# Synchronisation of the GpSimd staging of V in the narrow cross-attention stage

A Trainium2 kernel in raw Bass, reviewed for correctness before it was run.

## The reference

~~~python
import numpy as np
import jax
import jax.numpy as jnp
def _softmax(x, axis=-1):
    return jax.nn.softmax(x, axis=axis)
def _gelu(x):
    return jax.nn.gelu(x, approximate=True)
def _silu(x):
    return jax.nn.silu(x)
def _sigmoid(x):
    return jax.nn.sigmoid(x)
def _layernorm(x, axis=-1, eps=1e-05):
    m = jnp.mean(x, axis=axis, keepdims=True)
    v = jnp.var(x, axis=axis, keepdims=True)
    return (x - m) / jnp.sqrt(v + eps)
def _scatter_add(tgt, idx, src, axis=0):
    return tgt.at[idx].add(src)
def _segment_sum(src, seg, n):
    return jax.ops.segment_sum(src, seg, n)
kernel_name = 'mk_flamingo_gated_d2_seqx_r8_6dcc77'
def setup_inputs(seed: int=0):
    np.random.seed(seed)
    _w = jnp.asarray
    def _rec_inputs():
        import jax
        import jax.numpy as jnp
        _rk = jax.random.key(seed)
        x = -0.000125 + 0.9999 * jax.random.normal(jax.random.fold_in(_rk, 1), (8, 256, 128), jnp.float32)
        _lenS = 256 - jax.random.randint(jax.random.fold_in(_rk, 7), (8,), 0, max(1, 256 // 4) + 1, jnp.int32)
        _lenS2 = 1601 - jax.random.randint(jax.random.fold_in(_rk, 8), (8,), 0, max(1, 1601 // 4) + 1, jnp.int32)
        _ctx_768P = jax.random.normal(jax.random.fold_in(_rk, 11), (8, 16, 96), jnp.float32)
        _ctx_768c = jax.random.dirichlet(jax.random.fold_in(_rk, 511), 0.3 * jnp.ones((16,), jnp.float32), (8, 1601))
        _ctx_768t = jnp.einsum('bsk,bkd->bsd', _ctx_768c, _ctx_768P)
        _ctx_768t = _ctx_768t * jax.lax.rsqrt(jnp.mean(jnp.square(_ctx_768t)) + 1e-12) * 0.953939
        ctx_768 = 0.00272024 + 0.999456 * (_ctx_768t + 0.3 * jax.random.normal(jax.random.fold_in(_rk, 611), (8, 1601, 96), jnp.float32))
        _g = jax.random.normal(jax.random.fold_in(_rk, 9001), (2, 2), jnp.float32)
        _g = jnp.sign(_g) * jnp.maximum(jnp.abs(_g), 1.0) + (_g == 0) * 1.0
        g_xattn = _g[0]
        g_ffn = _g[1]
        return (x, ctx_768, g_xattn, g_ffn)
    x, ctx_768, g_xattn, g_ffn = _rec_inputs()
    def _L0_xattn_setup():
        import jax, jax.numpy as jnp
        import numpy as np
        B, N, M = (8, 512, 77)
        Q_DIM, CTX_DIM = (128, 96)
        H, D = (16, 64)
        INNER = H * D
        key = jax.random.key(seed)
        ks = jax.random.split(key, 7)
        x = jax.random.normal(ks[0], (B, N, Q_DIM), dtype=jnp.float32)
        context = jax.random.normal(ks[1], (B, M, CTX_DIM), dtype=jnp.float32)
        Wq = jax.random.normal(ks[2], (Q_DIM, INNER), dtype=jnp.float32) * Q_DIM ** (-0.5)
        Wk = jax.random.normal(ks[3], (CTX_DIM, INNER), dtype=jnp.float32) * CTX_DIM ** (-0.5)
        Wv = jax.random.normal(ks[4], (CTX_DIM, INNER), dtype=jnp.float32) * CTX_DIM ** (-0.5)
        Wo = jax.random.normal(ks[5], (INNER, Q_DIM), dtype=jnp.float32) * INNER ** (-0.5)
        bo = jax.random.normal(ks[6], (Q_DIM,), dtype=jnp.float32) * 0.01
        return {'x': x, 'context': context, 'Wq': Wq, 'Wk': Wk, 'Wv': Wv, 'Wo': Wo, 'bo': bo}
    _L0_xattn_all = _L0_xattn_setup()
    _L0_xattn_in = {k: v for k, v in _L0_xattn_all.items() if k in ('Wq', 'Wk', 'Wv', 'Wo', 'bo')}
    del _L0_xattn_all
    def _L0_ffn_setup():
        import jax, jax.numpy as jnp
        import numpy as np
        NQ, NK, H, DH = (128, 64, 8, 64)
        key = jax.random.key(seed)
        ks = jax.random.split(key, 8)
        b, n, d, g = (4, 512, 128, 4)
        di = H * DH
        s = lambda fan: 1.0 / np.sqrt(fan)
        return {'x': jax.random.normal(ks[0], (b, n, d), jnp.float32), 'w_qr': jax.random.normal(ks[1], (g, d), jnp.float32) * s(d), 'w_kvr': jax.random.normal(ks[2], (g, d), jnp.float32) * s(d), 'w_q': jax.random.normal(ks[3], (g, di, d), jnp.float32) * s(d), 'w_kv': jax.random.normal(ks[4], (g, 2 * di, d), jnp.float32) * s(d), 'w_out': jax.random.normal(ks[5], (g, d, di), jnp.float32) * s(di), 'null_kv': jax.random.normal(ks[6], (2, g, H, 1, DH), jnp.float32), 'null_token': jax.random.normal(ks[7], (1, 1, d), jnp.float32)}
    _L0_ffn_all = _L0_ffn_setup()
    _L0_ffn_in = {k: v for k, v in _L0_ffn_all.items() if k in ('w_qr', 'w_kvr', 'w_q', 'w_kv', 'w_out', 'null_kv', 'null_token')}
    del _L0_ffn_all
    def _L1_xattn_setup():
        import jax, jax.numpy as jnp
        import numpy as np
        N_HEADS = 16
        key = jax.random.key(seed)
        ks = jax.random.split(key, 8)
        b, l, m = (8, 128, 128)
        d_embed, d_cross = (128, 96)
        s_q = 1.0 / np.sqrt(d_embed)
        s_kv = 1.0 / np.sqrt(d_cross)
        return {'x': jax.random.normal(ks[0], (b, l, d_embed), jnp.float32), 'y': jax.random.normal(ks[1], (b, m, d_cross), jnp.float32), 'Wq': jax.random.normal(ks[2], (d_embed, d_embed), jnp.float32) * s_q, 'bq': jax.random.normal(ks[3], (d_embed,), jnp.float32) * 0.01, 'Wkv': jax.random.normal(ks[4], (2 * d_embed, d_cross), jnp.float32) * s_kv, 'bkv': jax.random.normal(ks[5], (2 * d_embed,), jnp.float32) * 0.01, 'Wo': jax.random.normal(ks[6], (d_embed, d_embed), jnp.float32) * s_q, 'bo': jax.random.normal(ks[7], (d_embed,), jnp.float32) * 0.01}
    _L1_xattn_all = _L1_xattn_setup()
    _L1_xattn_in = {k: v for k, v in _L1_xattn_all.items() if k in ('Wq', 'bq', 'Wkv', 'bkv', 'Wo', 'bo')}
    del _L1_xattn_all
    def _L1_ffn_setup():
        import jax, jax.numpy as jnp
        import numpy as np
        D = 128
        E = 12
        HS = 2 * D
        HR = 3 * D
        TAU = 1.5
        def _geglu(h):
            a, g = jnp.split(h, 2, axis=-1)
            return a * jax.nn.gelu(g, approximate=False)
        key = jax.random.key(seed)
        ks = jax.random.split(key, 12)
        def xavier(k, shape):
            fan_in, fan_out = (shape[-2], shape[-1])
            lim = jnp.sqrt(6.0 / (fan_in + fan_out))
            return jax.random.uniform(k, shape, jnp.float32, -lim, lim)
        x = jax.random.normal(ks[0], (2, 128, D), jnp.float32)
        Ws1 = xavier(ks[1], (D, 2 * HS))
        bs1 = jnp.zeros((2 * HS,), jnp.float32)
        Ws2 = xavier(ks[2], (HS, D))
        bs2 = jnp.zeros((D,), jnp.float32)
        We1 = xavier(ks[3], (E, D, 2 * HR))
        be1 = jnp.zeros((E, 2 * HR), jnp.float32)
        We2 = xavier(ks[4], (E, HR, D))
        be2 = jnp.zeros((E, D), jnp.float32)
        Wr = xavier(ks[5], (D, E))
        br = jnp.zeros((E,), jnp.float32)
        return {'x': x, 'Ws1': Ws1, 'bs1': bs1, 'Ws2': Ws2, 'bs2': bs2, 'We1': We1, 'be1': be1, 'We2': We2, 'be2': be2, 'Wr': Wr, 'br': br}
    _L1_ffn_all = _L1_ffn_setup()
    _L1_ffn_in = {k: v for k, v in _L1_ffn_all.items() if k in ('Ws1', 'bs1', 'Ws2', 'bs2', 'We1', 'be1', 'We2', 'be2', 'Wr', 'br')}
    del _L1_ffn_all
    return {'x': x, 'ctx_768': ctx_768, 'g_xattn': g_xattn, 'g_ffn': g_ffn, 'L0_xattn_Wq': _L0_xattn_in['Wq'], 'L0_xattn_Wk': _L0_xattn_in['Wk'], 'L0_xattn_Wv': _L0_xattn_in['Wv'], 'L0_xattn_Wo': _L0_xattn_in['Wo'], 'L0_xattn_bo': _L0_xattn_in['bo'], 'L0_ffn_w_qr': _L0_ffn_in['w_qr'], 'L0_ffn_w_kvr': _L0_ffn_in['w_kvr'], 'L0_ffn_w_q': _L0_ffn_in['w_q'], 'L0_ffn_w_kv': _L0_ffn_in['w_kv'], 'L0_ffn_w_out': _L0_ffn_in['w_out'], 'L0_ffn_null_kv': _L0_ffn_in['null_kv'], 'L0_ffn_null_token': _L0_ffn_in['null_token'], 'L1_xattn_Wq': _L1_xattn_in['Wq'], 'L1_xattn_bq': _L1_xattn_in['bq'], 'L1_xattn_Wkv': _L1_xattn_in['Wkv'], 'L1_xattn_bkv': _L1_xattn_in['bkv'], 'L1_xattn_Wo': _L1_xattn_in['Wo'], 'L1_xattn_bo': _L1_xattn_in['bo'], 'L1_ffn_Ws1': _L1_ffn_in['Ws1'], 'L1_ffn_bs1': _L1_ffn_in['bs1'], 'L1_ffn_Ws2': _L1_ffn_in['Ws2'], 'L1_ffn_bs2': _L1_ffn_in['bs2'], 'L1_ffn_We1': _L1_ffn_in['We1'], 'L1_ffn_be1': _L1_ffn_in['be1'], 'L1_ffn_We2': _L1_ffn_in['We2'], 'L1_ffn_be2': _L1_ffn_in['be2'], 'L1_ffn_Wr': _L1_ffn_in['Wr'], 'L1_ffn_br': _L1_ffn_in['br']}
def reference(x, ctx_768, g_xattn, g_ffn, L0_xattn_Wq, L0_xattn_Wk, L0_xattn_Wv, L0_xattn_Wo, L0_xattn_bo, L0_ffn_w_qr, L0_ffn_w_kvr, L0_ffn_w_q, L0_ffn_w_kv, L0_ffn_w_out, L0_ffn_null_kv, L0_ffn_null_token, L1_xattn_Wq, L1_xattn_bq, L1_xattn_Wkv, L1_xattn_bkv, L1_xattn_Wo, L1_xattn_bo, L1_ffn_Ws1, L1_ffn_bs1, L1_ffn_Ws2, L1_ffn_bs2, L1_ffn_We1, L1_ffn_be1, L1_ffn_We2, L1_ffn_be2, L1_ffn_Wr, L1_ffn_br):
    import jax
    import jax.numpy as jnp
    def _L0_xattn_ref(x, context, Wq, Wk, Wv, Wo, bo):
        import jax, jax.numpy as jnp
        import numpy as np
        B, N, M = (8, 512, 77)
        Q_DIM, CTX_DIM = (128, 96)
        H, D = (16, 64)
        INNER = H * D
        scale = D ** (-0.5)
        def heads(t):
            b, s, _ = t.shape
            return t.reshape(b, s, H, D).transpose(0, 2, 1, 3)
        q = heads(x @ Wq)
        k = heads(context @ Wk)
        v = heads(context @ Wv)
        scores = jnp.einsum('bhid,bhjd->bhij', q, k) * scale
        attn = jax.nn.softmax(scores, axis=-1)
        out = jnp.einsum('bhij,bhjd->bhid', attn, v)
        out = out.transpose(0, 2, 1, 3).reshape(x.shape[0], x.shape[1], INNER)
        return out @ Wo + bo
    def _L0_ffn_ref(x, w_qr, w_kvr, w_q, w_kv, w_out, null_kv, null_token):
        import jax, jax.numpy as jnp
        import numpy as np
        NQ, NK, H, DH = (128, 64, 8, 64)
        b, n, d = x.shape
        g = w_qr.shape[0]
        bidx = jnp.arange(b)[:, None, None]
        q_logits = jnp.einsum('bnd,gd->bgn', x, w_qr)
        q_top, q_idx = jax.lax.top_k(q_logits, NQ)
        q_scores = jax.nn.sigmoid(q_top)[..., None]
        queries = x[bidx, q_idx]
        kv_logits = jnp.einsum('bnd,gd->bgn', x, w_kvr)
        kv_top, kv_idx = jax.lax.top_k(kv_logits, NK)
        kv_scores = jax.nn.sigmoid(kv_top)[:, :, None, :, None]
        key_values = x[bidx, kv_idx]
        q = jnp.einsum('bgnd,ged->bgne', queries, w_q)
        kv = jnp.einsum('bgnd,ged->bgne', key_values, w_kv)
        k, v = jnp.split(kv, 2, axis=-1)
        heads = lambda t: t.reshape(b, g, -1, H, DH).transpose(0, 1, 3, 2, 4)
        q, k, v = (heads(q), heads(k), heads(v))
        v = v * kv_scores
        nk = jnp.broadcast_to(null_kv[0][None], (b, g, H, 1, DH))
        nv = jnp.broadcast_to(null_kv[1][None], (b, g, H, 1, DH))
        k = jnp.concatenate([nk, k], axis=-2)
        v = jnp.concatenate([nv, v], axis=-2)
        attn = jax.nn.softmax(jnp.einsum('bghid,bghjd->bghij', q, k) * DH ** (-0.5), axis=-1)
        o = jnp.einsum('bghij,bghjd->bghid', attn, v)
        o = o.transpose(0, 1, 3, 2, 4).reshape(b, g, NQ, H * DH)
        o = jnp.einsum('bgne,gde->bgnd', o, w_out)
        o = o * q_scores
        flat_idx = q_idx.reshape(b, g * NQ)
        flat_o = o.reshape(b, g * NQ, d)
        b2 = jnp.arange(b)[:, None]
        summed = jnp.zeros_like(x).at[b2, flat_idx].add(flat_o)
        counts = jnp.zeros((b, n), x.dtype).at[b2, flat_idx].add(1.0)[..., None]
        meaned = summed / jnp.clip(counts, 1e-05)
        return jnp.where(counts > 0, meaned, null_token)
    def _L1_xattn_ref(x, y, Wq, bq, Wkv, bkv, Wo, bo):
        import jax, jax.numpy as jnp
        import numpy as np
        N_HEADS = 16
        b, l, d = x.shape
        m = y.shape[1]
        h = N_HEADS
        dh = d // h
        q = (jnp.einsum('bld,ed->ble', x, Wq) + bq).reshape(b, l, h, dh)
        kv = (jnp.einsum('bmc,ec->bme', y, Wkv) + bkv).reshape(b, m, h, 2 * dh)
        k, v = (kv[..., :dh], kv[..., dh:])
        scale = 1.0 / jnp.sqrt(jnp.asarray(dh, x.dtype))
        att = jax.nn.softmax(jnp.einsum('blhd,bmhd->blmh', q, k) * scale, axis=2)
        out = jnp.einsum('blmh,bmhd->blhd', att, v).reshape(b, l, d)
        return jnp.einsum('bld,ed->ble', out, Wo) + bo
    def _L1_ffn_ref(x, Ws1, bs1, Ws2, bs2, We1, be1, We2, be2, Wr, br):
        import jax, jax.numpy as jnp
        import numpy as np
        D = 128
        E = 12
        HS = 2 * D
        HR = 3 * D
        TAU = 1.5
        def _geglu(h):
            a, g = jnp.split(h, 2, axis=-1)
            return a * jax.nn.gelu(g, approximate=False)
        B, T, Dm = x.shape
        xf = x.reshape(-1, Dm)
        ys = _geglu(xf @ Ws1 + bs1) @ Ws2 + bs2
        logits = (xf @ Wr + br) / TAU
        top_val, top_idx = jax.lax.top_k(logits, 2)
        top_w = jax.nn.softmax(top_val, axis=-1)
        onehot = jax.nn.one_hot(top_idx, E, dtype=x.dtype)
        w = jnp.einsum('nke,nk->ne', onehot, top_w)
        h = jnp.einsum('nd,edh->enh', xf, We1) + be1[:, None, :]
        act = _geglu(h)
        yE = jnp.einsum('enh,ehd->end', act, We2) + be2[:, None, :]
        yr = jnp.einsum('end,ne->nd', yE, w)
        return (ys + yr).reshape(B, T, Dm)
    x = x + jnp.tanh(g_xattn[0]) * _L0_xattn_ref(_layernorm(x, axis=-1), ctx_768, L0_xattn_Wq, L0_xattn_Wk, L0_xattn_Wv, L0_xattn_Wo, L0_xattn_bo)
    x = x + jnp.tanh(g_ffn[0]) * _L0_ffn_ref(_layernorm(x, axis=-1), L0_ffn_w_qr, L0_ffn_w_kvr, L0_ffn_w_q, L0_ffn_w_kv, L0_ffn_w_out, L0_ffn_null_kv, L0_ffn_null_token)
    x = x + jnp.tanh(g_xattn[1]) * _L1_xattn_ref(_layernorm(x, axis=-1), ctx_768, L1_xattn_Wq, L1_xattn_bq, L1_xattn_Wkv, L1_xattn_bkv, L1_xattn_Wo, L1_xattn_bo)
    x = x + jnp.tanh(g_ffn[1]) * _L1_ffn_ref(_layernorm(x, axis=-1), L1_ffn_Ws1, L1_ffn_bs1, L1_ffn_Ws2, L1_ffn_bs2, L1_ffn_We1, L1_ffn_be1, L1_ffn_We2, L1_ffn_be2, L1_ffn_Wr, L1_ffn_br)
    return x
_drawn_inputs = setup_inputs
def setup_inputs(seed=0):
    import zlib
    import numpy as np
    out = dict(_drawn_inputs(seed))
    spreads = {'g_ffn': (-1.0, 0.6),
     'L1_ffn_bs1': (0.0, 0.1),
     'L1_ffn_bs2': (0.0, 0.1),
     'L1_ffn_be1': (0.0, 0.296),
     'L1_ffn_be2': (0.0, 0.1),
     'L1_ffn_br': (0.0, 0.282)}
    factors = {'L0_xattn_bo': 3.7,
     'L0_ffn_null_kv': 4.596,
     'L1_xattn_bq': 25.601,
     'L1_xattn_bkv': 4.556,
     'L1_xattn_bo': 4.507}
    for name, (base, spread) in spreads.items():
        noise = np.random.default_rng([zlib.crc32(name.encode()), seed]).standard_normal(out[name].shape)
        drawn = base * np.exp(spread * noise) if base else spread * noise
        out[name] = jnp.asarray(drawn.astype(out[name].dtype))
    for name, factor in factors.items():
        out[name] = (out[name] * factor).astype(out[name].dtype)
    return out
~~~

## The kernel before

This version passed the check below.

Parts that the change does not touch are left out, as marked.

~~~python
from contextlib import ExitStack
import concourse.bass as bass
from concourse import mybir
P = 128
F32 = mybir.dt.float32
F16 = mybir.dt.float16
ALU = mybir.AluOpType
ACT = mybir.ActivationFunctionType
AX_X = mybir.AxisListType.X
NB, S, D = 8, 256, 128
NT = NB * S // P
TB = S // P
C, T = 96, 1601
C1 = C + 1
H = 16
NP = H // 2
KT = (T + P - 1) // P
KLAST = T - (KT - 1) * P
E0 = 64
EPS = 1e-5
SPLIT = 64.0
UNSPLIT = 1.0 / (SPLIT * SPLIT)
CHUNK = [(0, 401), (401, 400), (801, 400), (1201, 400)]
NC = len(CHUNK)
UNITS = H * TB
# ... lines 26 to 34 left out
class Pool_:
    def __init__(self, nc, ctx, tag):
        self.nc, self.ctx, self.tag = nc, ctx, tag
    def sb(self, name, shape, dt=F32):
        return self.ctx.enter_context(self.nc.sbuf_tensor(f"{self.tag}_{name}", shape, dt))
    def ps(self, name, shape, dt=F32):
        return self.ctx.enter_context(self.nc.psum_tensor(f"{self.tag}_{name}", shape, dt))
    def sem(self, name):
        return self.ctx.enter_context(self.nc.semaphore(f"{self.tag}_{name}"))
# ... lines 44 to 94 left out
def wide_setup(nc, A, wide_M, wide_VO, gate):
    HB = 4
# ... lines 97 to 135 left out
RING = 3
PRING = 4
PAIR = 2 * S
# ... lines 139 to 159 left out
def wide_attention(nc, A, x, xnT, wide_M, wide_VO, bias, ident):
    MAXIMA = 2 * TB * NC
    FIRST = NP + NP * MAXIMA + 1
    BATCH = NP + NP * MAXIMA + 1 + TB * NP
# ... lines 164 to 441 left out
G, NQ, NK, HR, E = 4, 128, 64, 8, 64
KK = NK + 1
CH = HR * E // P
def routed_attention(nc, A, x, xn, xnT, null, gate, ident):
    with ExitStack() as ctx:
# ... lines 447 to 473 left out
        V = m.sb("V", [KK, 2, HR * E])
# ... lines 475 to 480 left out
        PT = m.sb("PT", [KK, 2, CH, S])
# ... lines 482 to 531 left out
        with nc.Block() as block:
# ... lines 533 to 713 left out
            def _(dve):
                FIRST_STEPS = 13
                BATCH_STEPS = G * (2 * TB + FIRST_STEPS + 4) + 4 + 2 * TB
# ... lines 717 to 741 left out
                    dve.wait_ge(exk_done, s + 1)
                    c.step(dve.tensor_scalar(exk[:, par:par + 1], exk[:, par:par + 1], 1.0, None, ALU.add))
                    dve.reciprocal(kvs[:, par:par + 1], exk[:, par:par + 1]).then_inc(kvs_done, 1)
                def null_key(b, g, par):
                    s = b * G + g
                    dve.wait_ge(k_kept, s + 1)
                    dve.wait_ge(v_kept, s + 1)
                    dve.tensor_copy(V[NK:KK, par, :], nv[NK:KK, g, :])
                    dve.tensor_copy(kT[:, par, :, NK:KK], nk[:, g, :, None]).then_inc(null_in, 1)
                def first():
                    c = Chain(dve, own)
                    dve.wait_ge(const, 3)
                    dve.wait_ge(w_in, 16 * 7)
                    route(c, 0, 0, 0)
                    weigh(c, 0, 0, 0)
                    null_key(0, 0, 0)
                    assert c.n == FIRST_STEPS, c.n
                def step(b, g, has_next):
                    s = b * G + g
                    par = g % 2
                    nb, ng = following(b, g)
                    if g == 0:
                        step.chain = Chain(dve, own, FIRST_STEPS + BATCH_STEPS * b)
                    c = step.chain
                    for i in range(TB):
                        dve.wait_ge(s_full, TB * s + i + 1)
                        v = pS[:, :, 0:CH * KK].rearrange("p e (c k) -> p e c k", c=CH)
                        c.step(dve.tensor_reduce(m8[:, i], v, AX_X, ALU.max))
                        dve.tensor_tensor(Pr[:, i], v, m8[:, i, :, :, None].to_broadcast([P, 2, CH, KK]),
                                          ALU.subtract).then_inc(s_kept, 1)
                    if has_next:
                        route(c, nb, ng, 1 - par)
                    for i in range(TB):
                        dve.wait_ge(e_done, TB * s + i + 1)
                        c.step(dve.tensor_reduce(m8[:, i], Pr[:, i], AX_X, ALU.add))
                        dve.reciprocal(r8[:, i], m8[:, i]).then_inc(r_done, 1)
                    if has_next:
                        weigh(c, nb, ng, 1 - par)
                    c.step(dve.tensor_scalar(exq[:, par, :], exq[:, par, :], 1.0, None, ALU.add))
                    c.step(dve.reciprocal(exq[:, par, :], exq[:, par, :]))
                    c.step(dve.tensor_tensor(qs[:, par, :], exq[:, par, :], mask[:, par, :], ALU.mult))
                    if g == 0:
                        c.step(dve.tensor_copy(cnt[:, :], mask[:, par, :]))
                    else:
                        c.step(dve.tensor_tensor(cnt[:, :], cnt[:, :], mask[:, par, :], ALU.add))
                    for i in range(TB):
                        dve.wait_ge(t_odd, TB * s + i + 1)
                        dve.tensor_copy(PT[:, 1, :, i * P:(i + 1) * P],
                                        pA[0:KK, :].rearrange("p (c q) -> p c q", c=CH)).then_inc(odd_kept, 1)
                    if has_next:
                        null_key(nb, ng, 1 - par)
                    dve.wait_ge(y_full, s + 1)
                    dve.wait_ge(y_kept, TB * s)
                    for i in range(TB):
                        y = pV[:, i * P:(i + 1) * P]
                        if g == 0:
                            dve.tensor_scalar(summed[:, i, :], y, qs[:, par, i:i + 1], None,
                                              ALU.mult).then_inc(y_kept, 1)
                        else:
                            dve.scalar_tensor_tensor(summed[:, i, :], y, qs[:, par, i:i + 1], summed[:, i, :],
                                                     ALU.mult, ALU.add).then_inc(y_kept, 1)
                    if g == G - 1:
                        c.step(dve.tensor_scalar(inv[:, :], cnt[:, :], 1e-5, None, ALU.max))
                        c.step(dve.reciprocal(inv[:, :], inv[:, :]))
                        c.step(dve.tensor_scalar(inv[:, :], inv[:, :], gate, None, ALU.mult))
                        c.step(dve.tensor_scalar(none[:, :], cnt[:, :], 0.0, None, ALU.is_equal))
                        dve.wait_ge(y_kept, TB * (s + 1))
                        for i in range(TB):
                            xt = x[:, TB * b + i, :]
                            c.step(dve.scalar_tensor_tensor(xt, summed[:, i, :], inv[:, i:i + 1], xt,
                                                            ALU.mult, ALU.add))
                            c.step(dve.scalar_tensor_tensor(xt, null, none[:, i:i + 1], xt, ALU.mult, ALU.add))
                        if has_next:
                            assert c.n == BATCH_STEPS, c.n
                steps(dve, step, first)
def routed_layouts(n, a):
    import numpy as np
    wkv = n["L0_ffn_w_kv"].reshape(G, 2, HR * E, D)
    router = np.stack([n["L0_ffn_w_qr"], n["L0_ffn_w_kvr"]], 1)
    a["r_router"] = np.broadcast_to(router.transpose(2, 0, 1)[:, :, :, None], (D, G, 2, P))
    a["r_wq"] = n["L0_ffn_w_q"].transpose(2, 0, 1)
    a["r_wk"] = wkv[:, 0].transpose(2, 0, 1)
    a["r_wv"] = wkv[:, 1].transpose(2, 0, 1)
    a["r_wo"] = n["L0_ffn_w_out"].reshape(G, D, CH, P).transpose(3, 0, 2, 1)
    nkv = n["L0_ffn_null_kv"].reshape(2, G, HR * E)
    a["r_null_k"] = nkv[0].reshape(G, CH, P).transpose(2, 0, 1)
    a["r_null_v"] = nkv[1][None]
DH = D // H
GH = 4
NG = H // GH
QD = P // GH
VD = DH + 1
def narrow_attention(nc, A, x, xnT, bias, gate, ident):
    MAXIMA = 2 * TB * NC
    VT = 3
    NV = (KT + VT - 1) // VT
    PREP = NG + NG * NC + NV
    FIRST = PREP + NP * MAXIMA + 1
    BATCH = PREP + NP * MAXIMA + 1 + TB * NP + 2
    PER_SLOT = 3
    QSLOTS = (PREP + PER_SLOT - 1) // PER_SLOT
    with ExitStack() as ctx:
        m = Pool_(nc, ctx, "na")
        wq = m.sb("wq", [D, NG, P])
        bq = m.sb("bq", [P, NG])
        wk = m.sb("wk", [C1, NG, P])
        wv = m.sb("wv", [C1, H * VD])
        wo = m.sb("wo", [D, D])
        lows = m.sb("lows", [P, 2])
        fold = m.sb("fold", [P, 2 * VD])
        ctxT = m.sb("ctxT", [C1, T])
        k16 = m.sb("k16", [P, 2, NG, T], F16)
        kh = m.sb("kh", [P, 2, CHUNK[0][1]], F16)
        q16 = m.sb("q16", [P, 2, H * S], F16)
        qa = m.sb("qa", [P, S])
        q_h = m.sb("q_h", [P, S], F16)
        vall = m.sb("vall", [P, 2, KT, H * VD])
        vst = m.sb("vst", [P, 2, KT, 2, QD])
        prob = m.sb("prob", [P, PRING + 1, PAIR])
        acc = m.sb("acc", [P, 2, S])
        mx = m.sb("mx", [P, UNITS * NC])
        mu = m.sb("mu", [P, UNITS])
        shift = m.sb("shift", [UNITS, P], F16)
        att = m.sb("att", [P, TB, H, VD])
        rec = m.sb("rec", [P, TB, H])
        attn = m.sb("attn", [P, TB, D])
        attnT = m.sb("attnT", [D, TB * P])
        scores = m.ps("scores", [P, RING + 1, PAIR])
        helper = m.ps("helper", [P, 2, 512])
        pacc = m.ps("pacc", [P, 2, 512])
        w_in = m.sem("w_in")
        w_ready = m.sem("w_ready")
        ctxT_in = m.sem("ctxT_in")
        v_clear = m.sem("v_clear")
        v_staged = m.sem("v_staged")
        kh_ready = m.sem("kh_ready")
        q_step = m.sem("q_step")
        filled = m.sem("helper_filled")
        freed = m.sem("helper_freed")
        prepared = m.sem("prepared")
        mu_ready = m.sem("mu_ready")
        shift_in = m.sem("shift_in")
        scores_ready = m.sem("scores_ready")
        exp_done = m.sem("exp_done")
        pv_done = m.sem("pv_done")
        acc_ready = m.sem("acc_ready")
        out_step = m.sem("out_step")
        attn_ready = m.sem("attn_ready")
        def prep_items(kind, t):
            if kind != "first":
                return range(0)
            return range(PER_SLOT * t, min(PER_SLOT * (t + 1), PREP))
        def maxima(kind, t):
            if kind == "first":
                return range(4 * (t - QSLOTS), 4 * (t - QSLOTS + 1)) if QSLOTS <= t < QSLOTS + 4 else range(0)
            if kind == "idle":
                return range(0)
            return range(2 * t, 2 * t + 2) if t < 8 else range(0)
        assert QSLOTS + 4 <= KT
        def start_fill(b, p, kind, par):
            if isinstance(p, int) and p == 0:
                return FIRST + BATCH * b, (FIRST + BATCH * par) % 2
            if kind == "idle":
                return FIRST + BATCH * b + TB * (p - 1), (FIRST + BATCH * par) % 2
            return (FIRST + BATCH * b + PREP + MAXIMA + (MAXIMA + TB) * (p - 1),
                    (FIRST + BATCH * par + PREP + MAXIMA) % 2)
        def is_p(p, v):
            return isinstance(p, int) and p == v
        with nc.Block() as block:
            @block.sync
            def _(sp):
                for sb_, name in ((wq, "n_wq"), (bq, "n_bq"), (wk, "n_wk"), (wv, "n_wv"), (wo, "n_wo"),
                                  (lows, "n_lows"), (fold, "n_fold")):
                    sp.dma_start(sb_[:], A[name]).then_inc(w_in, 16)
                def load_T(b):
                    if b >= 1:
                        sp.wait_ge(filled, PREP if b == 1 else FIRST + BATCH * (b - 2) + PREP)
                    sp.dma_start(ctxT[:, :], A["ctxT"][b]).then_inc(ctxT_in, 16)
                def put_shift(b):
                    n = FIRST if b == 0 else FIRST + BATCH * b - TB - 2
                    sp.wait_ge(freed, n)
                    for i in range(GH):
                        row = QD * i + 3 * DH
                        for g in range(NG):
                            h, u = GH * g + i, 2 * (NG * i + g)
                            sp.dma_start(q16[row:row + 1, b % 2, h * S:(h + 1) * S].rearrange("a (q n) -> a q n", q=TB),
                                         shift[u:u + TB, :]).then_inc(shift_in, 16)
                load_T(0)
                load_T(1)
                put_shift(0)
                for b in range(1, NB):
                    if b + 1 < NB:
                        load_T(b + 1)
                    put_shift(b)
            @block.gpsimd
            def _(pool):
                pool.memset(vall[:, :, KT - 1, :], 0.0).then_inc(v_clear, 1)
                pool.memset(vst[:, :, :, :, :], 0.0).then_inc(v_clear, 1)
                pool.wait_ge(v_clear, 2)
                def batch(b, buf, prepares):
                    pool.wait_ge(prepared, b + 1)
                    with pool.Fori(0, NP // 2) as i:
                        for par in range(2):
                            p = 2 * i + par
                            pool.wait_ge(pv_done, KT * (b * NP + p))
                            for j in range(2):
                                pool.tensor_copy(vst[:, par, :, j, 0:VD],
                                                 vall[:, buf, :, bass.ds((2 * p + j) * VD, VD)]).then_inc(v_staged, 1)
                over_batches(pool, batch)
            @block.tensor
            def _(pe):
                def fill(f):
                    if not (isinstance(f, int) and f < 2):
                        pe.wait_ge(freed, f - 1)
                def prepare(nb, j, f, bank):
                    fill(f)
                    if j < NG:
                        ins = pe.matmul(helper[:, bank, 0:S], wq[:, j, :], xnT[:, bass.ds(nb * S, S)],
                                        start=True, stop=True)
                    elif j < NG + NG * NC:
                        g, c = divmod(j - NG, NC)
                        c0, w = CHUNK[c]
                        if j == NG:
                            pe.wait_ge(ctxT_in, 16 * nb + 16)
                        ins = pe.matmul(helper[:, bank, 0:w], wk[:, g, :], ctxT[:, c0:c0 + w], start=True, stop=True)
                    else:
                        t0 = VT * (j - NG - NG * NC)
                        for i, t in enumerate(range(t0, min(t0 + VT, KT))):
                            ins = pe.matmul(helper[0:keys(t), bank, i * H * VD:(i + 1) * H * VD],
                                            ctxT[:, t * P:t * P + keys(t)], wv[:, :], start=True, stop=True)
                    ins.then_inc(filled, 1)
                def maximum(buf, p, g, k, f, bank):
                    c0, w = CHUNK[k % NC]
                    fill(f)
                    pe.matmul(helper[:, bank, 0:w], q16[:, buf, bass.ds((4 * p + k // NC) * P, P)],
                              k16[:, buf, g, c0:c0 + w], start=True, stop=True).then_inc(filled, 1)
                def turn_mu(nb, f, bank):
                    pe.wait_ge(mu_ready, nb + 1)
                    fill(f)
                    pe.transpose(helper[0:UNITS, bank, 0:P], mu[:, :], ident[:, :]).then_inc(filled, 1)
                def score(b, p, g, buf, t):
                    n = (b * NP + p) * KT + t
                    if t == 0 and is_p(p, 0):
                        pe.wait_ge(shift_in, 16 * H * (b + 1))
                    pe.wait_ge(exp_done, KT + n - since_last(t, RING) + 1)
                    pe.matmul(scores[0:keys(t), score_slot(t), :], k16[:, buf, g, t * P:t * P + keys(t)],
                              q16[:, buf, bass.ds(p * PAIR, PAIR)], start=True, stop=True).then_inc(scores_ready, 1)
                def attend(p, par, t):
                    for j in range(2):
                        r = QD * (2 * (t % 2) + j)
                        ins = pe.matmul(pacc[r:r + QD, par, 0:S], vst[0:keys(t), par, t, j, :],
                                        prob[0:keys(t), prob_slot(t), j * S:(j + 1) * S],
                                        start=(t < 2), stop=(t >= KT - 2))
                    ins.then_inc(pv_done, 1)
                def project(b, p, par, f, bank):
                    pe.wait_ge(acc_ready, b * NP + p + 3)
                    for i in range(TB):
                        fill(f + i)
                        pe.matmul(helper[:, (bank + i) % 2, 0:2 * VD], acc[:, par, i * P:(i + 1) * P], fold[:, :],
                                  start=True, stop=True).then_inc(filled, 1)
                def output(b, f, bank):
                    pe.wait_ge(attn_ready, b + 1)
                    fill(f)
                    for i in range(TB):
                        ins = pe.transpose(helper[:, bank, i * P:(i + 1) * P], attn[:, i, :], ident[:, :])
                    ins.then_inc(filled, 1)
                    pe.wait_ge(freed, f + 1)
                    for i in range(TB):
                        ins = pe.matmul(helper[:, (bank + 1) % 2, i * P:(i + 1) * P], attnT[:, i * P:(i + 1) * P],
                                        wo[:, :], start=True, stop=True)
                    ins.then_inc(filled, 1)
                def batch(b, buf, prepares):
                    def pair(p, par, kind, g):
                        f, bank = start_fill(b, p, kind, buf)
                        n = (b * NP + p) * KT
                        k = 0
                        gn = g + 1 if par == 1 and not is_p(p, NP - 1) else g
                        for t in range(KT):
                            if t + 2 < KT:
                                score(b, p, g, buf, t + 2)
                            elif kind == "last":
                                score(b + 1, 0, 0, 1 - buf, t + 2 - KT)
                            elif not is_p(p, NP - 1):
                                score(b, p + 1, gn, buf, t + 2 - KT)
                            for i in prep_items(kind, t):
                                prepare(b + 1, i, f + k, (bank + k) % 2)
                                k += 1
                            for i in maxima(kind, t):
                                maximum(1 - buf, p, g, i, f + k, (bank + k) % 2)
                                k += 1
                            if t == 2 and not is_p(p, 0):
                                project(b, p - 1, 1 - par, f + k, (bank + k) % 2)
                                k += TB
                            if kind == "last" and t == 9:
                                turn_mu(b + 1, f + k, (bank + k) % 2)
                                k += 1
                            if t == 1:
                                pe.wait_ge(acc_ready, b * NP + p + 1)
                                pe.wait_ge(v_staged, 2 * (b * NP + p + 1))
                            if t % 2 == 1 or t == KT - 1:
                                pe.wait_ge(exp_done, KT + n + t + 1)
                                if t % 2 == 1:
                                    attend(p, par, t - 1)
                                attend(p, par, t)
                        if is_p(p, NP - 1):
                            project(b, p, par, f + k, (bank + k) % 2)
                            k += TB
                            output(b, f + k, (bank + k) % 2)
                    over_pairs(pe, pair, prepares)
                pe.wait_ge(w_ready, 4)
                for j in range(PREP):
                    prepare(0, j, j, j % 2)
                pe.wait_ge(prepared, 1)
                for p in range(NP):
                    for k in range(MAXIMA):
                        maximum(0, p, p // 2, k, PREP + MAXIMA * p + k, (PREP + k) % 2)
                turn_mu(0, FIRST - 1, (FIRST - 1) % 2)
                for t in range(2):
                    score(0, 0, 0, 0, t)
                over_batches(pe, batch)
            @block.scalar
            def _(act):
                act.sem_inc(exp_done, KT)
                act.sem_inc(acc_ready, 2)
                def keep_k_hi(nb, j, f, bank):
                    w = CHUNK[(j - NG) % NC][1]
                    act.wait_ge(filled, f + 1)
                    act.activation(kh[:, bank, 0:w], helper[:, bank, 0:w], ACT.Copy).then_inc(kh_ready, 1)
                def keep_acc(b, p, par):
                    act.wait_ge(pv_done, KT * (b * NP + p + 2))
                    act.activation(acc[:, par, :], pacc[:, par, 0:S], ACT.Copy).then_inc(acc_ready, 1)
                def batch(b, buf, prepares):
                    def pair(p, par, kind, _):
                        f, bank = start_fill(b, p, kind, buf)
                        n = (b * NP + p) * KT
                        for t in range(KT):
                            act.wait_ge(scores_ready, n + t + 1)
                            act.wait_ge(pv_done, KT + n + t - since_last(t, PRING) + 1)
                            act.activation(prob[0:keys(t), prob_slot(t), :],
                                           scores[0:keys(t), score_slot(t), :], ACT.Exp,
                                           scale=UNSPLIT).then_inc(exp_done, 1)
                            if t == 0 and not is_p(p, 0):
                                keep_acc(b, p - 1, 1 - par)
                            for i in prep_items(kind, t):
                                if NG <= i < NG + NG * NC:
                                    keep_k_hi(b + 1, i, f + i, (bank + i) % 2)
                        if is_p(p, NP - 1):
                            keep_acc(b, p, par)
                    over_pairs(act, pair, prepares)
                for j in range(NG, NG + NG * NC):
                    keep_k_hi(0, j, j, j % 2)
                over_batches(act, batch)
            @block.vector
            def _(dve):
                dve.sem_inc(pv_done, KT)
                dve.memset(q16[:, :, :], 0.0).then_inc(q_step, 1)
                dve.tensor_tensor(x[:, :, :], x[:, :, :], bias[:, None, :].to_broadcast([P, NT, D]),
                                  ALU.add).then_inc(q_step, 1)
                dve.wait_ge(w_in, 16 * 7)
                dve.tensor_scalar(wk[:, :, :], wk[:, :, :], SPLIT, None, ALU.mult).then_inc(w_ready, 1)
                dve.tensor_scalar(wq[:, :, :], wq[:, :, :], SPLIT * DH ** -0.5, None, ALU.mult).then_inc(w_ready, 1)
                dve.tensor_scalar(bq[:, :], bq[:, :], SPLIT * DH ** -0.5, None, ALU.mult).then_inc(w_ready, 1)
                dve.tensor_scalar(wo[:, :], wo[:, :], gate, None, ALU.mult).then_inc(w_ready, 1)
                dve.wait_ge(w_ready, 4)
                dve.wait_ge(q_step, 2)
                dve.wait_ge(v_clear, 2)
                def prepare(nb, buf, j, f, bank):
                    dve.wait_ge(filled, f + 1)
                    if j < NG:
                        s = 2 + (2 + GH) * (NG * nb + j)
                        dve.wait_ge(q_step, s)
                        dve.tensor_scalar(qa[:, :], helper[:, bank, 0:S], bq[:, j:j + 1], None,
                                          ALU.add).then_inc(q_step, 1)
                        dve.wait_ge(q_step, s + 1)
                        dve.tensor_copy(q_h[:, :], qa[:, :]).then_inc(q_step, 1)
                        dve.wait_ge(q_step, s + 2)
                        for i in range(GH):
                            r = slice(QD * i, QD * (i + 1))
                            h = GH * j + i
                            dve.scalar_tensor_tensor(q16[r, buf, h * S:(h + 1) * S], q_h[r, :], lows[r, 1:2],
                                                     qa[r, :], ALU.mult, ALU.add).then_inc(q_step, 1)
                        dve.wait_ge(q_step, s + 2 + GH)
                        dve.sem_inc(freed, 1)
                    elif j < NG + NG * NC:
                        g, c = divmod(j - NG, NC)
                        c0, w = CHUNK[c]
                        dve.wait_ge(kh_ready, NG * NC * nb + j - NG + 1)
                        dve.scalar_tensor_tensor(k16[:, buf, g, c0:c0 + w], kh[:, bank, 0:w], lows[:, 0:1],
                                                 helper[:, bank, 0:w], ALU.mult, ALU.add).then_inc(freed, 1)
                    else:
                        t0 = VT * (j - NG - NG * NC)
                        n = min(VT, KT - t0)
                        k = keys(t0 + n - 1)
                        assert n == 1 or k == P
                        dve.tensor_copy(vall[0:k, buf, t0:t0 + n, :].rearrange("p t v -> p (t v)"),
                                        helper[0:k, bank, 0:n * H * VD]).then_inc(freed, 1)
                        if j == PREP - 1:
                            dve.wait_ge(freed, f + 1)
                            dve.sem_inc(prepared, 1)
                def maximum(p, k, f, bank):
                    w = CHUNK[k % NC][1]
# ... lines 1143 to 1244 left out
NE, HRT, HSH, TAU = 12, 384, 256, 1.5
RC, SC = HRT // P, HSH // P
BLK = 512
NBLK = NB * S // BLK
BT = BLK // P
def experts(nc, A, x, xnT, bias, gate, ident):
    CHUNKS = SC + NE * RC
    with ExitStack() as ctx:
# ... lines 1253 to 1263 left out
        L = m.sb("logits", [P, NT, NE])
# ... lines 1265 to 1445 left out
def expert_layouts(n, a):
# ... lines 1447 to 1455 left out
    a["e_br"] = np.tile(n["L1_ffn_br"].reshape(1, NE), (P, 1))
# ... lines 1457 to 1487 left out
def store(nc, x, out):
    with nc.semaphore("stored") as stored, nc.Block() as block:
# ... lines 1490 to 1494 left out
ROWVECS = [G_XATTN0, G_FFN0, G_XATTN1, G_FFN1]
# ... lines 1496 to 1523 left out
def laid_out(i):
    import numpy as np
    f = np.float32
    B, T_, C_ = i["ctx_768"].shape
# ... lines 1528 to 1530 left out
    tile = lambda v: np.tile(np.asarray(v).reshape(1, -1), (P, 1))
# ... lines 1532 to 1548 left out
def kernel(**inputs):
# ... lines 1550 to 1554 left out
    A = {k: nc.dram_tensor(k, v.shape, F32, kind="ExternalInput").ap() for k, v in arrays.items()}
    out = nc.dram_tensor("out", (P, NT, D), F32, kind="ExternalOutput").ap()
# ... lines 1557 to 1561 left out
~~~

## The change

The GpSimd program copies each head pair's V slices from `vall` into the padded `vst` layout that TensorE uses as stationary operand. The change drops GpSimd's own wait on `prepared` at the top of each batch. Staging is then paced by `pv_done` alone, which already says when a `vst` half is free and trails TensorE's progress through the batches. The aim is a shorter GpSimd stream that can start staging earlier.

~~~diff
--- before.py
+++ after.py
@@ -938,9 +938,8 @@
                 pool.memset(vall[:, :, KT - 1, :], 0.0).then_inc(v_clear, 1)
                 pool.memset(vst[:, :, :, :, :], 0.0).then_inc(v_clear, 1)
                 pool.wait_ge(v_clear, 2)
                 def batch(b, buf, prepares):
-                    pool.wait_ge(prepared, b + 1)
                     with pool.Fori(0, NP // 2) as i:
                         for par in range(2):
                             p = 2 * i + par
                             pool.wait_ge(pv_done, KT * (b * NP + p))
~~~

## The check

The check is the build for the chip, then a run in the instruction-level simulator with its race detector on. The run must end, and the outputs must be finite and agree with the reference within bounds. The ways it can end:

A. it passes
B. a data race: two accesses to the same memory (SBUF, PSUM or DRAM) that nothing orders, a PSUM bank conflict among them
C. a semaphore race: a wait that different increments can meet, or an increment or clear that is not ordered with a wait and can change what the wait sees
D. deadlock or hang: instructions wait on each other for ever, whether the build finds the cycle, the simulator stops, or the run times out
E. NaN or inf turns up in an output or on the way
F. wrong values: finite, but they differ from the reference by more than the check allows
G. a read of memory that was never written or still holds another tile's data, or an access out of bounds
H. the build refuses the kernel: no space, an operand or instruction that the hardware rules do not allow, or a check of the builder such as low-precision accumulation
I. the chip stops the program with an error

## The review, before the run

**What the removed wait ordered.** DVE writes `vall` in the V branch of `prepare`. It bumps `prepared` only after the last such copy: `dve.wait_ge(freed, f + 1)`, then `dve.sem_inc(prepared, 1)`. GpSimd reads `vall[:, buf, :, ...]` across all 13 key tiles. With the wait gone, the only gate left before a read is `pool.wait_ge(pv_done, KT * (b * NP + p))`.

**Batches 1 to 7.** KT = 13 and NP = 8. DVE seeds `pv_done` with 13, so at p = 0 the threshold 104·b is met once 8b − 1 pairs have been attended.
- V for batch b is prepared during pair 0 of batch b − 1. PREP = 4 + 16 + 5 = 25 items at three per slot fill slots 0 to 8.
- The maxima of slots 9 to 12 pass `pe.wait_ge(freed, f - 1)`. That wait already covers the last V evacuation.
- PE's later attends follow in PE order, and they raise `pv_done`.
- The chain DVE write → `freed` → PE → `pv_done` → GpSimd therefore holds, and the dropped wait is redundant here.

**Batch 0.** This is the least trusted place, because batch 0 is prepared before any attend has run.
- p = 0 waits for `pv_done >= 0`, which is no wait at all.
- p = 1 waits for `pv_done >= 13`. `dve.sem_inc(pv_done, KT)`, DVE's first instruction, satisfies it long before any V exists.
- p = 2 waits for 26, so the first real pair must be finished. PE reaches that only after `pe.wait_ge(prepared, 1)`, so this read is ordered.

Four copies are left with nothing between them and the DVE writes of `vall[:, 0]`: two pairs, two heads each. GpSimd needs only two memsets and `v_clear >= 2` before issuing them. DVE must first do the `q16` memset, the bias add, the weight-DMA wait and the scaling. It then handles 20 Q and K items before reaching V at j = 20. GpSimd will read well before the write.

No edge runs the other way either. `v_staged` is waited on only by PE at t = 1 of a pair, after the initial preparation, so DVE does not learn before its batch 0 writes of `vall` that GpSimd has read. The `vall` read and write are unordered in both directions.

**What the early read returns.** The only initialised part is `vall[:, :, KT - 1, :]`, cleared by GpSimd itself. Tiles 0 to 11 hold whatever an earlier stage left there, or NaN if those bytes were never written. An uninitialised or stale read could therefore be reported at the copy, before the DVE write exposes the race. The bytes probably overlap larger earlier stages, which favours old finite data. If nothing were reported, heads 0 to 3 of batch 0 would use stale V and its values would be wrong.

**Checked and safe.**
- `vst` reuse: the `pv_done` threshold still holds each half until pair p − 2 is attended.
- `vst` to PE: `pe.wait_ge(v_staged, 2 * (b * NP + p + 1))` is unchanged and GpSimd still increments twice per pair. Counts match, so there is no deadlock.
- `prepared` is still incremented once per batch and PE still waits on it. No clear or competing increment is introduced.
- Clearing of `vall`'s tail: DVE waits for `v_clear >= 2` before writing `vall[0:65, buf, 12]`.
- Reuse of a `vall` half two batches later: PE's `v_staged` wait at t = 1 of the old last pair precedes the new V fills.
- PSUM: `helper`, `pacc` and `scores` protocols are untouched, and GpSimd touches no PSUM.
- Shapes, dtypes and allocation are unchanged, so the build sees nothing new.
- The Trainium skill's architecture overview says engines run as independent processors that synchronise only through semaphores. Issue order in the source therefore closes nothing here.

Chances: A 2%, B 60%, C 2%, D 1%, E 6%, F 3%, G 25%, H 0.5%, I 0.5%.

Forecast: B.

## The result

The version read memory that it had not written, or went out of bounds.

~~~text
RuntimeError: Attempt to read data for sbuf tensor na_vall (id: 98) accessed memory that's potentially conflicting with
  - wa_q_hi (line 39, 
~~~

## The repair

A later version passed the same check. Against the failing version:

~~~diff
--- before.py
+++ after.py
@@ -936,18 +936,19 @@
             @block.gpsimd
             def _(pool):
                 pool.memset(vall[:, :, KT - 1, :], 0.0).then_inc(v_clear, 1)
                 pool.memset(vst[:, :, :, :, :], 0.0).then_inc(v_clear, 1)
                 pool.wait_ge(v_clear, 2)
                 def batch(b, buf, prepares):
                     with pool.Fori(0, NP // 2) as i:
                         for par in range(2):
                             p = 2 * i + par
+                            pool.wait_ge(prepared, b + 1)
                             pool.wait_ge(pv_done, KT * (b * NP + p))
                             for j in range(2):
                                 pool.tensor_copy(vst[:, par, :, j, 0:VD],
                                                  vall[:, buf, :, bass.ds((2 * p + j) * VD, VD)]).then_inc(v_staged, 1)
                 over_batches(pool, batch)
             @block.tensor
             def _(pe):
                 def fill(f):
                     if not (isinstance(f, int) and f < 2):
~~~

## Why

**The fault.** The deleted line was `pool.wait_ge(prepared, b + 1)`. It was the only thing in the printed code that held GpSimd's first reads of `vall` until DVE had filled it. What remained before each read was `pool.wait_ge(pv_done, KT * (b * NP + p))`. That wait says a `vst` half is free to overwrite. For the first two pairs of batch 0 it says nothing about the source.

**The arithmetic.** KT is 13 and NP is 8. In batch 0 the thresholds are as follows.
- p = 0 waits for 0, which always holds.
- p = 1 waits for 13, which DVE's first instruction, `dve.sem_inc(pv_done, KT)`, supplies.
- p = 2 waits for 26, so 13 real increments are needed. TensorE can make them only after `pe.wait_ge(prepared, 1)`.

The four copies of the first two pairs, two heads each, are therefore not held behind the preparation.

**The order of events.** GpSimd runs two memsets, waits for `v_clear`, and reaches the first copy. In the printed code DVE fills `vall` only in the last branch of `prepare`, from item j = 20 on (NG + NG * NC = 4 + 16). Before that come the weight DMAs, the scaling, and twenty Q and K items that also pass through TensorE, the K items through ScalarE as well.

The copy reads `vall[:, buf, :, ...]`, all 13 key tiles. GpSimd itself has cleared only tile `KT - 1`. Tiles 0 to 11 have no writer yet in this stage. `vall` comes from a per-stage `ExitStack`, so its bytes can be bytes that an earlier stage used. The simulator found them still belonging to `wa_q_hi` and refused the read of `na_vall`. The prefix suggests the wide attention stage, but the line that sets that tag is left out.

**Why later batches are not at risk, by reading.** V of batch b + 1 is prepared in slots 6 to 8 of pair 0 of batch b. The `freed` waits in the maxima that follow put those copies before the later attends that raise `pv_done`. No run tests this on its own.

**The repair.** One line does the work: the added `pool.wait_ge(prepared, b + 1)`. `prepared` is raised after `dve.wait_ge(freed, f + 1)` on the last item. For batch 0 that is `freed >= 25`, one increment for each of the 25 items, so every V copy has completed. This restores the missing write-to-read order. It is a cure and does not merely silence the check.

The new place, inside the `par` loop, is not what matters. The earlier version held the same wait once, above the `Fori`, and passed. Inside the loop it runs eight times per batch, and after the first it is already satisfied. The `pv_done` wait is unchanged and still guards reuse of `vst`.

**Not settled.** The message is cut off. It does not show which copy was refused, or whether other tensors were listed beside `wa_q_hi`. No run shows whether the race detector would also have reported the unordered read and write.

## On a chip

Yes, by the code: no skill page shows a chip checking which tensor owns SBUF bytes, so the early copies can stage stale bytes, still raise `v_staged`, and let TensorE use wrong V for heads 0 to 3 of batch 0 (not run). The Trainium skill's architecture overview supports this, since engines run in parallel and are ordered only by semaphores.

## The review in hindsight

The review named the cause and worked it out correctly: batch 0, thresholds 0 and 13, four unguarded copies, only tile `KT - 1` initialised. It then chose B and gave G 25%.

The step that went wrong is the choice of which symptom comes first. The review wrote "GpSimd will read well before the write" and "An uninitialised or stale read could therefore be reported at the copy, before the DVE write exposes the race". It then leaned on "favours old finite data", as if old finite bytes would let the read through. That was assumed without checking: for a read like this `tensor_copy`, the simulator refuses bytes that still belong to an earlier tile, finite or not.

The code already showed that no write stood behind the read. `Pool_.sb` takes memory inside a stage's own `ExitStack`, and in batch 0 nothing in the stage writes tiles 0 to 11 of `vall` before DVE does. A race takes two accesses, and here the first one alone was already illegal. Its own ordering argument pointed to G.

## What to carry to other kernels

Before removing a wait as redundant, work out the first trips separately. A semaphore seeded ahead of the loop, such as `pv_done` with KT here, satisfies early thresholds that real work satisfies later. Separate "the destination is free" from "the source is filled": one wait may not prove both. When a consumer can run ahead of a buffer's first write in its stage, check whether the read itself would be refused: here the run ended on that refusal and not on a race report.
